# A change to a kernel

A Trainium2 kernel in Tile for eight cores. Each change is traced through the code before it is run; then its result is given, and at the end why.

## The inputs

From the reference program:

~~~python
kernel_name = 'mk_cond_resid_d1_seqx_r2_73e926'
_drawn_inputs = setup_float32
def setup_float32(seed: int=0):
    np.random.seed(seed)
    _w = jnp.asarray
    def _rec_inputs():
        import jax
        import jax.numpy as jnp
        _rk = jax.random.key(0)
        x = 0.0001044 + 1 * jax.random.normal(jax.random.fold_in(_rk, 1), (16, 512, 512), jnp.float32)
        _lenS = 512 - jax.random.randint(jax.random.fold_in(_rk, 7), (16,), 0, max(1, 512 // 4) + 1, jnp.int32)
        _lenS2 = 512 - jax.random.randint(jax.random.fold_in(_rk, 8), (16,), 0, max(1, 512 // 4) + 1, jnp.int32)
        cond_1024 = 0.00141218 + 0.997886 * jax.random.normal(jax.random.fold_in(_rk, 11), (16, 512), jnp.float32)
        return (x, cond_1024)
    x, cond_1024 = _rec_inputs()
    def _L0_cond_setup():
        import jax, jax.numpy as jnp
        import numpy as np
        B, T, C = (64, 256, 512)
        key = jax.random.key(0)
        ks = jax.random.split(key, 17)
        s_in = 1.0 / np.sqrt(C)
        def lin(kw, kb, fan_in):
            s = 1.0 / np.sqrt(fan_in)
            W = jax.random.uniform(kw, (C, fan_in), jnp.float32, -s, s)
            b = jax.random.uniform(kb, (C,), jnp.float32, -s, s)
            return (W, b)
        Wxz, bxz = lin(ks[0], ks[1], C)
        Whz, bhz = lin(ks[2], ks[3], C)
        Wxr, bxr = lin(ks[4], ks[5], C)
        Whr, bhr = lin(ks[6], ks[7], C)
        Wxh, bxh = lin(ks[8], ks[9], C)
        Whh, bhh = lin(ks[10], ks[11], C)
        Whq, bhq = lin(ks[12], ks[13], C)
        X = jax.random.normal(ks[14], (B, T, C), jnp.float32)
        h0 = jax.random.normal(ks[15], (B, C), jnp.float32)
        return {'X': X, 'h0': h0, 'Wxz': Wxz, 'bxz': bxz, 'Whz': Whz, 'bhz': bhz, 'Wxr': Wxr, 'bxr': bxr, 'Whr': Whr, 'bhr': bhr, 'Wxh': Wxh, 'bxh': bxh, 'Whh': Whh, 'bhh': bhh, 'Whq': Whq, 'bhq': bhq}
    _L0_cond_all = _L0_cond_setup()
    _L0_cond_in = {k: v for k, v in _L0_cond_all.items() if k in ('Wxz', 'bxz', 'Whz', 'bhz', 'Wxr', 'bxr', 'Whr', 'bhr', 'Wxh', 'bxh', 'Whh', 'bhh', 'Whq', 'bhq')}
    del _L0_cond_all
    return {'x': x, 'cond_1024': cond_1024, 'L0_cond_Wxz': _L0_cond_in['Wxz'], 'L0_cond_bxz': _L0_cond_in['bxz'], 'L0_cond_Whz': _L0_cond_in['Whz'], 'L0_cond_bhz': _L0_cond_in['bhz'], 'L0_cond_Wxr': _L0_cond_in['Wxr'], 'L0_cond_bxr': _L0_cond_in['bxr'], 'L0_cond_Whr': _L0_cond_in['Whr'], 'L0_cond_bhr': _L0_cond_in['bhr'], 'L0_cond_Wxh': _L0_cond_in['Wxh'], 'L0_cond_bxh': _L0_cond_in['bxh'], 'L0_cond_Whh': _L0_cond_in['Whh'], 'L0_cond_bhh': _L0_cond_in['bhh'], 'L0_cond_Whq': _L0_cond_in['Whq'], 'L0_cond_bhq': _L0_cond_in['bhq']}
def setup_float32(seed=0):
    import zlib
    import numpy as np
    out = dict(_drawn_inputs(seed))
    spreads = {}
    factors = {'cond_1024': 3.353,
     'L0_cond_bxz': 22.801,
     'L0_cond_Whz': 4.098,
     'L0_cond_bhz': 24.378,
     'L0_cond_Wxr': 8.0,
     'L0_cond_bxr': 200.0,
     'L0_cond_Whr': 8.0,
     'L0_cond_bhr': 200.0,
     'L0_cond_bxh': 4.701,
     'L0_cond_bhh': 4.614}
    for name, (base, spread) in spreads.items():
        noise = np.random.default_rng([zlib.crc32(name.encode()), seed]).standard_normal(out[name].shape)
        drawn = base * np.exp(spread * noise) if base else spread * noise
        out[name] = jnp.asarray(drawn.astype(out[name].dtype))
    for name, factor in factors.items():
        out[name] = (out[name] * factor).astype(out[name].dtype)
    return out
def setup_inputs():
    return {k: jnp.asarray(v).astype(jnp.bfloat16) for k, v in setup_float32(0).items()}
~~~

## The kernel

This version passes the check below.

~~~python
from concourse import bass, mybir
import concourse.tile as tile
BF = mybir.dt.bfloat16
F32 = mybir.dt.float32
AF = mybir.ActivationFunctionType
ALU = mybir.AluOpType
T, C = 512, 512
S = 10
L = 48
W = 32
M = W + L
NB = 2
NC = S * NB
G = 6
NT = L // G
ROWS = G * NC
P = "L0_cond_"
GATES = ("r", "z", "h")
def input_shard_spec():
    ax = ("core_a", "core_b", "hbm")
    return {"x": (ax, None, None), "cond_1024": (ax, None)}
def kernel(tc, ins, outs):
    nc = tc.nc
    x, cond, out = ins["x"], ins["cond_1024"], outs[0]
    XB = T * C
    def rows_of(t, b, t0):
        return bass.AP(t, b * XB + t0 * C, [[L * C, S], [C, G], [1, C]])
    with (
        tc.sbuf_pool(name="const", bufs=1) as cp,
        tc.sbuf_pool(name="work", bufs=3) as wk,
        tc.psum_pool(name="ps", bufs=1) as ps,
    ):
        ident = cp.tile([128, 128], BF, name="ident")
        nc.gpsimd.memset(ident[:], 1.0)
        nc.gpsimd.affine_select(
            out=ident[:], in_=ident[:], compare_op=ALU.is_equal, fill=0.0, base=0,
            pattern=[[-1, 128]], channel_multiplier=1,
        )
        ones = cp.tile([1, 128], BF, name="ones")
        nc.gpsimd.memset(ones[:], 1.0)
        small = cp.tile([32, 128], BF, name="small")
        rowof = {}
        for i, n in enumerate(("bxr", "bhr", "bxz", "bhz", "bxh", "bhh")):
            nc.sync.dma_start(out=small[4 * i:4 * i + 4, :], in_=ins[P + n].rearrange("(a p) -> a p", p=128))
            rowof[n] = 4 * i
        nc.sync.dma_start(out=small[24:32, :], in_=cond.rearrange("b (a p) -> b a p", p=128))
        xn = []
        for i in range(NT):
            t = cp.tile([128, C], BF, name=f"xn{i}")
            xn.append(t)
        xe = cp.tile([64, C], BF, name="xe")
        def load_x(i):
            for b in range(NB):
                nc.sync.dma_start(out=xn[i][60 * b:60 * b + 60, :], in_=rows_of(x, b, G * i))
        wnat = {}
        def load_w(n):
            t = cp.tile([128, 4, C], BF, name="wn_" + n)
            nc.sync.dma_start(out=t[:], in_=ins[P + n].rearrange("(a p) c -> p a c", p=128))
            wnat[n] = t
        for i in range(4):
            load_x(i)
        load_w("Wxr")
        load_w("Wxz")
        load_w("Wxh")
        load_w("Whr")
        load_w("Whz")
        load_w("Whh")
        for i in range(4, NT):
            load_x(i)
        for b in range(NB):
            nc.sync.dma_start(out=xe[W * b:W * b + W, :], in_=x[b, L * S:T, :])
        load_w("Whq")
        bq = cp.tile([1, C], BF, name="bq")
        nc.sync.dma_start(out=bq[:], in_=ins[P + "bhq"].rearrange("(a c) -> a c", a=1))
        xy = []
        for g in range(NT):
            t = cp.tile([128, C], BF, name=f"xy{g}")
            for b in range(NB):
                nc.sync.dma_start(out=t[60 * b:60 * b + 60, :], in_=rows_of(x, b, W + G * g))
            xy.append(t)
        xy0 = cp.tile([64, C], BF, name="xyA")
        for b in range(NB):
            nc.sync.dma_start(out=xy0[W * b:W * b + W, :], in_=x[b, 0:W, :])
        TAGS = ["pr0", "pr1", "pz", "ph0", "ph1", "q0", "q1", "q2"]
        rot = [0]
        def ps_any(shape, dt, among=TAGS):
            tag = among[rot[0] % len(among)]
            rot[0] += 1
            return ps.tile(shape, dt, tag=tag, name="pst")
        ev = [0]
        def evac(o, i):
            ev[0] += 1
            if ev[0] % 2:
                nc.vector.tensor_copy(o, i)
            else:
                nc.scalar.activation(o, i, AF.Copy)
        pt = ps_any([128, 32], BF)
        nc.tensor.transpose(pt[:], small[:], ident[0:32, 0:32])
        bias = cp.tile([128, 3, 4], F32, name="bias")
        for i in range(3):
            tmpb = wk.tile([128, 4], F32, tag="tmpb", name="tmpb")
            nc.vector.tensor_copy(tmpb[:], pt[:, 8 * i:8 * i + 4])
            nc.vector.tensor_tensor(bias[:, i, :], tmpb[:], pt[:, 8 * i + 4:8 * i + 8], op=ALU.add)
        H = [wk.tile([128, 2, NC], BF, tag=f"H{h}", name=f"H{h}") for h in range(2)]
        for h in range(2):
            nc.vector.memset(H[h][:], 0.0)
            nc.vector.tensor_copy(
                H[h][:, :, 0:NB].rearrange("p a b -> p b a"),
                pt[:, 24:32].rearrange("p (b a) -> p b a", b=NB)[:, :, 2 * h:2 * h + 2],
            )
        wT = {}
        def trans_w(n, among=TAGS):
            t = cp.tile([128, 4, C], BF, name="wT_" + n)
            wT[n] = t
            for q in range(2):
                p2 = ps_any([128, 2, C], BF, among)
                for kk in range(2):
                    k = 2 * q + kk
                    for a in range(4):
                        nc.tensor.transpose(p2[:, kk, 128 * a:128 * a + 128], wnat[n][:, a, 128 * k:128 * k + 128], ident[:])
                evac(t[:, 2 * q:2 * q + 2, :], p2[:])
        xT = {}
        def trans_x(i, among=TAGS):
            src, rows = (xn[i], ROWS) if i < NT else (xe, 64)
            t = cp.tile([128, 4, rows], BF, name=f"xT{i}")
            xT[i] = t
            p2 = ps_any([128, 4, 128], BF, among)
            for k in range(4):
                nc.tensor.transpose(p2[:, k, 0:rows], src[0:rows, 128 * k:128 * k + 128], ident[0:rows, 0:rows])
            evac(t[:], p2[:, :, 0:rows])
        xp = {g: cp.tile([128, L, 4, NC + NB], BF, name="xp_" + g) for g in GATES}
        def proj(g, m, tiles, among=TAGS):
            gi = GATES.index(g)
            n = "Wx" + g
            if tiles[0] < NT:
                pp = ps_any([128, len(tiles), G, S, NB], F32, among)
                for a, i in enumerate(tiles):
                    for k in range(4):
                        nc.tensor.matmul(
                            pp[:, a],
                            wT[n][:, k, 128 * m:128 * m + 128],
                            xT[i][:, k, :].rearrange("p (b k j) -> p j k b", k=S, j=G),
                            start=(k == 0), stop=(k == 3),
                        )
                o = xp[g][:, G * tiles[0]:G * tiles[0] + G * len(tiles), m, 0:NC]
                src = pp[:].rearrange("p a j k b -> p (a j) (k b)")
            else:
                pp = ps_any([128, W, NB], F32, among)
                for k in range(4):
                    nc.tensor.matmul(
                        pp[:], wT[n][:, k, 128 * m:128 * m + 128], xT[NT][:, k, :].rearrange("p (b j) -> p j b", b=NB),
                        start=(k == 0), stop=(k == 3),
                    )
                o = xp[g][:, 0:W, m, NC:NC + NB]
                src = pp[:]
            ev[0] += 1
            if ev[0] % 2:
                nc.vector.tensor_scalar(o, src, bias[:, gi, m:m + 1], None, op0=ALU.add)
            else:
                nc.scalar.activation(o, src, AF.Identity, bias=bias[:, gi, m:m + 1])
        for i in range(4):
            trans_x(i)
        for g in GATES:
            trans_w("Wx" + g)
        for g in GATES:
            trans_w("Wh" + g)
            for m in range(4):
                proj(g, m, [0, 1, 2, 3])
        Q = ["q0", "q1", "q2"]
        fill = {}
        def later(step, f, *a):
            fill.setdefault(step, []).append((f, a))
        for i in range(4, 9):
            later(i - 3, trans_x, i, Q)
        n = 0
        for g in GATES:
            for m in range(4):
                later(6 + n, proj, g, m, [4, 5, 6, 7], Q)
                later(24 + n, proj, g, m, [8], Q)
                n += 1
        later(20, trans_w, "Whq", Q)
        hist = [cp.tile([128, 4, NB, S, G], BF, name=f"hist{g}") for g in range(NT)]
        hist0 = cp.tile([128, 4, NB, W], BF, name="histA")
        recv = [cp.tile([128, 8, C], BF, name=f"recv{g}") for g in range(NT)]
        recv0 = cp.tile([64, 8, C], BF, name="recvA")
        every = [list(range(8))]
        def emit_y(g):
            rows = ROWS if g >= 0 else 64
            hs = hist[g][:].rearrange("p a b k j -> p a (b k j)") if g >= 0 else hist0[:].rearrange("p a b j -> p a (b j)")
            xs = xy[g] if g >= 0 else xy0
            py = ps_any([128, C], F32, Q)
            nc.tensor.matmul(py[0:rows, :], ones[:, 0:rows], bq[:], start=True, stop=False)
            for k in range(4):
                nc.tensor.matmul(py[0:rows, :], hs[:, k, :], wT["Whq"][:, k, :], start=False, stop=(k == 3))
            y = cp.tile([rows, C], BF, name=f"y{g}")
            for q in range(4):
                sl = slice(128 * q, 128 * q + 128)
                nc.vector.tensor_tensor(y[:, sl], py[0:rows, sl], xs[0:rows, sl], op=ALU.add)
            rc = recv[g] if g >= 0 else recv0
            recv_sem = cc.sems[g + 1]
            inc = cc.remote_dma_broadcast_einops(rc[0:rows], y[:], remote_sem=recv_sem, repeat="R p f -> S p R f")
            cc.wait_inc(recv_sem, inc, acquire=[rc[0:rows]])
            for r in range(8):
                for b in range(NB):
                    if g >= 0:
                        nc.sync.dma_start(out=rows_of(out, NB * r + b, W + G * g), in_=rc[60 * b:60 * b + 60, r, :])
                    else:
                        nc.sync.dma_start(out=out[NB * r + b, 0:W, :], in_=rc[W * b:W * b + W, r, :])
        with tc.collective(
            replica_groups=every, sems=NT + 1,
            shared_outs=[recv0[:]] + [r[0:ROWS] for r in recv],
        ) as cc:
            def step(j):
                nonlocal H
                c, off = (j, 0) if j < L else (j - L, NB)
                xin = lambda g, lo, hi: xp[g][:, c, lo:hi, off:off + NC]
                pr = [ps.tile([128, 2, NC], F32, tag=f"pr{h}", name="pr") for h in range(2)]
                pz = ps.tile([128, 4, NC], F32, tag="pz", name="pz")
                ph = [ps.tile([128, 2, NC], F32, tag=f"ph{h}", name="ph") for h in range(2)]
                def seed(pt_, g, lo, hi):
                    nc.tensor.matmul(pt_[:], ident[:], xin(g, lo, hi), start=True, stop=False)
                def mm(pt_, n, ml, m, k, src):
                    nc.tensor.matmul(
                        pt_[:, ml, :], wT[n][:, k, 128 * m:128 * m + 128], src[k // 2][:, k % 2, :],
                        start=False, stop=(k == 3 and ml == pt_.shape[1] - 1),
                    )
                for h in range(2):
                    seed(pr[h], "r", 2 * h, 2 * h + 2)
                seed(pz, "z", 0, 4)
                for h in range(2):
                    seed(ph[h], "h", 2 * h, 2 * h + 2)
                for kh in range(2):
                    for m in range(4):
                        for k in (2 * kh, 2 * kh + 1):
                            mm(pr[m // 2], "Whr", m % 2, m, k, H)
                R, RH, Z, Zc, ZH, TT, A, Hn = [], [], [], [], [], [], [], []
                for h in range(2):
                    r_ = wk.tile([128, 2, NC], BF, tag=f"R{h}", name="R")
                    nc.scalar.activation(r_[:], pr[h][:], AF.Sigmoid)
                    rh = wk.tile([128, 2, NC], BF, tag=f"RH{h}", name="RH")
                    nc.vector.tensor_tensor(rh[:], r_[:], H[h][:], op=ALU.mult)
                    RH.append(rh)
                for kh in range(2):
                    for m in range(4):
                        for k in (2 * kh, 2 * kh + 1):
                            mm(pz, "Whz", m, m, k, H)
                z_ = wk.tile([128, 4, NC], BF, tag="Z", name="Z")
                nc.scalar.activation(z_[:], pz[:], AF.Sigmoid)
                zc = wk.tile([128, 4, NC], BF, tag="Zc", name="Zc")
                nc.vector.tensor_scalar(zc[:], z_[:], -1.0, 1.0, op0=ALU.mult, op1=ALU.add)
                zh = wk.tile([128, 4, NC], BF, tag="ZH", name="ZH")
                for h in range(2):
                    nc.vector.tensor_tensor(zh[:, 2 * h:2 * h + 2], z_[:, 2 * h:2 * h + 2], H[h][:], op=ALU.mult)
                for kh in range(2):
                    for m in range(4):
                        for k in (2 * kh, 2 * kh + 1):
                            mm(ph[m // 2], "Whh", m % 2, m, k, RH)
                for h in range(2):
                    t_ = wk.tile([128, 2, NC], BF, tag=f"T{h}", name="T")
                    nc.scalar.activation(t_[:], ph[h][:], AF.Tanh)
                    a_ = wk.tile([128, 2, NC], BF, tag=f"A{h}", name="A")
                    nc.vector.tensor_tensor(a_[:], t_[:], zc[:, 2 * h:2 * h + 2], op=ALU.mult)
                    hn = wk.tile([128, 2, NC], BF, tag=f"H{h}", name="Hn")
                    nc.vector.tensor_tensor(hn[:], a_[:], zh[:, 2 * h:2 * h + 2], op=ALU.add)
                    Hn.append(hn)
                H = Hn
                for h in range(2):
                    if j < W:
                        nc.gpsimd.tensor_copy(hist0[:, 2 * h:2 * h + 2, :, j], H[h][:, :, 0:NB])
                    else:
                        g, jj = divmod(j - W, G)
                        nc.gpsimd.tensor_copy(
                            hist[g][:, 2 * h:2 * h + 2, :, :, jj],
                            H[h][:].rearrange("p a (k b) -> p a b k", b=NB),
                        )
            for j in range(M):
                for f, a in fill.get(j, ()):
                    f(*a)
                step(j)
                if j == W + 2:
                    emit_y(-1)
                if j >= W and (j - W) % G == G - 1:
                    emit_y((j - W) // G)
~~~

## The check

Each version is built for the chip and then run in the instruction-level simulator with its race detector on. The run must end, and the outputs must be finite and agree with the reference within bounds. A version can fail by a data race, a semaphore race, a deadlock, NaN or inf, wrong values, a read of memory that it has not written, or a refusal by the build. The simulator fills memory that was never written with NaN and refuses most reads of bytes that still belong to an earlier tile. Tile gives a tile its slot at its first write; tiles of one tag take their slots in the order in which the code first writes them, while other ready work may be reordered; a deadlock over slots is found when the kernel is built.

## Change 1, to the kernel above

~~~diff
--- before.py
+++ after.py
@@ -36,64 +36,61 @@
             out=ident[:], in_=ident[:], compare_op=ALU.is_equal, fill=0.0, base=0,
             pattern=[[-1, 128]], channel_multiplier=1,
         )
-        ones = cp.tile([1, 128], BF, name="ones")
-        nc.gpsimd.memset(ones[:], 1.0)
+        sel = cp.tile([128, 128], BF, name="sel")
+        nc.gpsimd.affine_select(
+            out=sel[:], in_=ident[:], compare_op=ALU.not_equal, fill=1.0, base=-ROWS,
+            pattern=[[0, 128]], channel_multiplier=1,
+        )
+        xn = [cp.tile([128, C], BF, name=f"xn{i}") for i in range(NT)]
+        xe = cp.tile([64, C], BF, name="xe")
         small = cp.tile([32, 128], BF, name="small")
-        rowof = {}
-        for i, n in enumerate(("bxr", "bhr", "bxz", "bhz", "bxh", "bhh")):
-            nc.sync.dma_start(out=small[4 * i:4 * i + 4, :], in_=ins[P + n].rearrange("(a p) -> a p", p=128))
-            rowof[n] = 4 * i
-        nc.sync.dma_start(out=small[24:32, :], in_=cond.rearrange("b (a p) -> b a p", p=128))
-        xn = []
-        for i in range(NT):
-            t = cp.tile([128, C], BF, name=f"xn{i}")
-            xn.append(t)
-        xe = cp.tile([64, C], BF, name="xe")
-        def load_x(i):
+        wnat = {}
+        def load_x(eng, i):
             for b in range(NB):
-                nc.sync.dma_start(out=xn[i][60 * b:60 * b + 60, :], in_=rows_of(x, b, G * i))
-        wnat = {}
+                eng.dma_start(out=xn[i][60 * b:60 * b + 60, :], in_=rows_of(x, b, G * i))
         def load_w(n):
             t = cp.tile([128, 4, C], BF, name="wn_" + n)
             nc.sync.dma_start(out=t[:], in_=ins[P + n].rearrange("(a p) c -> p a c", p=128))
             wnat[n] = t
-        for i in range(4):
-            load_x(i)
-        load_w("Wxr")
-        load_w("Wxz")
-        load_w("Wxh")
-        load_w("Whr")
-        load_w("Whz")
-        load_w("Whh")
-        for i in range(4, NT):
-            load_x(i)
+        load_x(nc.scalar, 0)
+        for i, n in enumerate(("bxr", "bhr", "bxz", "bhz", "bxh", "bhh")):
+            nc.scalar.dma_start(out=small[4 * i:4 * i + 4, :], in_=ins[P + n].rearrange("(a p) -> a p", p=128))
+        nc.scalar.dma_start(out=small[24:32, :], in_=cond.rearrange("b (a p) -> b a p", p=128))
+        for n in ("Wxr", "Wxz", "Wxh", "Whr", "Whz", "Whh"):
+            load_w(n)
+        for i in range(1, NT):
+            load_x(nc.sync, i)
         for b in range(NB):
             nc.sync.dma_start(out=xe[W * b:W * b + W, :], in_=x[b, L * S:T, :])
         load_w("Whq")
-        bq = cp.tile([1, C], BF, name="bq")
-        nc.sync.dma_start(out=bq[:], in_=ins[P + "bhq"].rearrange("(a c) -> a c", a=1))
+        bhq = ins[P + "bhq"].rearrange("(a c) -> a c", a=1)
+        xyA = cp.tile([128, C], BF, name="xyA")
+        nc.gpsimd.memset(xyA[:], 0.0)
+        for b in range(NB):
+            nc.sync.dma_start(out=xyA[W * b:W * b + W, :], in_=x[b, 0:W, :])
+        nc.sync.dma_start(out=xyA[ROWS:ROWS + 1, :], in_=bhq)
         xy = []
         for g in range(NT):
             t = cp.tile([128, C], BF, name=f"xy{g}")
             for b in range(NB):
                 nc.sync.dma_start(out=t[60 * b:60 * b + 60, :], in_=rows_of(x, b, W + G * g))
+            nc.sync.dma_start(out=t[ROWS:ROWS + 1, :], in_=bhq)
             xy.append(t)
-        xy0 = cp.tile([64, C], BF, name="xyA")
-        for b in range(NB):
-            nc.sync.dma_start(out=xy0[W * b:W * b + W, :], in_=x[b, 0:W, :])
-        TAGS = ["pr0", "pr1", "pz", "ph0", "ph1", "q0", "q1", "q2"]
-        rot = [0]
-        def ps_any(shape, dt, among=TAGS):
-            tag = among[rot[0] % len(among)]
-            rot[0] += 1
+        TAGS = ["pr0", "pr1", "pz0", "pz1", "ph0", "ph1", "q0", "q1"]
+        Q = ["q0", "q1"]
+        rot = [0, 0]
+        def ps_any(shape, dt, q=False):
+            tags = Q if q else TAGS
+            tag = tags[rot[q] % len(tags)]
+            rot[q] += 1
             return ps.tile(shape, dt, tag=tag, name="pst")
         ev = [0]
-        def evac(o, i):
+        def evac(o, i, eng=None):
             ev[0] += 1
-            if ev[0] % 2:
+            if eng == "act" or (eng is None and ev[0] % 2):
+                nc.scalar.activation(o, i, AF.Copy)
+            else:
                 nc.vector.tensor_copy(o, i)
-            else:
-                nc.scalar.activation(o, i, AF.Copy)
         pt = ps_any([128, 32], BF)
         nc.tensor.transpose(pt[:], small[:], ident[0:32, 0:32])
         bias = cp.tile([128, 3, 4], F32, name="bias")
@@ -108,176 +105,217 @@
                 H[h][:, :, 0:NB].rearrange("p a b -> p b a"),
                 pt[:, 24:32].rearrange("p (b a) -> p b a", b=NB)[:, :, 2 * h:2 * h + 2],
             )
-        wT = {}
-        def trans_w(n, among=TAGS):
-            t = cp.tile([128, 4, C], BF, name="wT_" + n)
-            wT[n] = t
+        wT = {n: cp.tile([128, 4, C], BF, name="wT_" + n) for n in ("Wxr", "Wxz", "Wxh", "Whr", "Whz", "Whh", "Whq")}
+        def trans_w(n):
             for q in range(2):
-                p2 = ps_any([128, 2, C], BF, among)
+                p2 = ps_any([128, 2, C], BF)
                 for kk in range(2):
                     k = 2 * q + kk
                     for a in range(4):
                         nc.tensor.transpose(p2[:, kk, 128 * a:128 * a + 128], wnat[n][:, a, 128 * k:128 * k + 128], ident[:])
-                evac(t[:, 2 * q:2 * q + 2, :], p2[:])
-        xT = {}
-        def trans_x(i, among=TAGS):
+                evac(wT[n][:, 2 * q:2 * q + 2, :], p2[:])
+        def trans_w_part(n, k):
+            p2 = ps_any([128, C], BF, q=True)
+            for a in range(4):
+                nc.tensor.transpose(p2[:, 128 * a:128 * a + 128], wnat[n][:, a, 128 * k:128 * k + 128], ident[:])
+            return lambda: evac(wT[n][:, k, :], p2[:], "act")
+        xT = [cp.tile([128, 4, ROWS if i < NT else 64], BF, name=f"xT{i}") for i in range(NT + 1)]
+        def trans_x(i, q=True):
             src, rows = (xn[i], ROWS) if i < NT else (xe, 64)
-            t = cp.tile([128, 4, rows], BF, name=f"xT{i}")
-            xT[i] = t
-            p2 = ps_any([128, 4, 128], BF, among)
+            p2 = ps_any([128, 4, 128], BF, q=q)
             for k in range(4):
                 nc.tensor.transpose(p2[:, k, 0:rows], src[0:rows, 128 * k:128 * k + 128], ident[0:rows, 0:rows])
-            evac(t[:], p2[:, :, 0:rows])
+            return lambda: evac(xT[i][:], p2[:, :, 0:rows], "act")
         xp = {g: cp.tile([128, L, 4, NC + NB], BF, name="xp_" + g) for g in GATES}
-        def proj(g, m, tiles, among=TAGS):
+        def proj(g, m, i, q=True):
             gi = GATES.index(g)
             n = "Wx" + g
-            if tiles[0] < NT:
-                pp = ps_any([128, len(tiles), G, S, NB], F32, among)
-                for a, i in enumerate(tiles):
-                    for k in range(4):
-                        nc.tensor.matmul(
-                            pp[:, a],
-                            wT[n][:, k, 128 * m:128 * m + 128],
-                            xT[i][:, k, :].rearrange("p (b k j) -> p j k b", k=S, j=G),
-                            start=(k == 0), stop=(k == 3),
-                        )
-                o = xp[g][:, G * tiles[0]:G * tiles[0] + G * len(tiles), m, 0:NC]
-                src = pp[:].rearrange("p a j k b -> p (a j) (k b)")
+            if i < NT:
+                pp = ps_any([128, G, S, NB], F32, q=q)
+                mv = lambda k: xT[i][:, k, :].rearrange("p (b k j) -> p j k b", k=S, j=G)
+                o = xp[g][:, G * i:G * i + G, m, 0:NC]
+                src = pp[:].rearrange("p j k b -> p j (k b)")
             else:
-                pp = ps_any([128, W, NB], F32, among)
-                for k in range(4):
-                    nc.tensor.matmul(
-                        pp[:], wT[n][:, k, 128 * m:128 * m + 128], xT[NT][:, k, :].rearrange("p (b j) -> p j b", b=NB),
-                        start=(k == 0), stop=(k == 3),
-                    )
+                pp = ps_any([128, W, NB], F32, q=q)
+                mv = lambda k: xT[i][:, k, :].rearrange("p (b j) -> p j b", b=NB)
                 o = xp[g][:, 0:W, m, NC:NC + NB]
                 src = pp[:]
-            ev[0] += 1
-            if ev[0] % 2:
-                nc.vector.tensor_scalar(o, src, bias[:, gi, m:m + 1], None, op0=ALU.add)
-            else:
-                nc.scalar.activation(o, src, AF.Identity, bias=bias[:, gi, m:m + 1])
-        for i in range(4):
-            trans_x(i)
+            for k in range(4):
+                nc.tensor.matmul(pp[:], wT[n][:, k, 128 * m:128 * m + 128], mv(k), start=(k == 0), stop=(k == 3))
+            def fin(eng="act"):
+                if eng == "act":
+                    nc.scalar.activation(o, src, AF.Identity, bias=bias[:, gi, m:m + 1])
+                else:
+                    nc.vector.tensor_scalar(o, src, bias[:, gi, m:m + 1], None, op0=ALU.add)
+            return fin
+        trans_x(0, q=False)()
         for g in GATES:
             trans_w("Wx" + g)
+            for m in range(4):
+                proj(g, m, 0, q=False)("act" if m % 2 else "dve")
         for g in GATES:
             trans_w("Wh" + g)
-            for m in range(4):
-                proj(g, m, [0, 1, 2, 3])
-        Q = ["q0", "q1", "q2"]
-        fill = {}
-        def later(step, f, *a):
-            fill.setdefault(step, []).append((f, a))
-        for i in range(4, 9):
-            later(i - 3, trans_x, i, Q)
-        n = 0
-        for g in GATES:
-            for m in range(4):
-                later(6 + n, proj, g, m, [4, 5, 6, 7], Q)
-                later(24 + n, proj, g, m, [8], Q)
-                n += 1
-        later(20, trans_w, "Whq", Q)
-        hist = [cp.tile([128, 4, NB, S, G], BF, name=f"hist{g}") for g in range(NT)]
-        hist0 = cp.tile([128, 4, NB, W], BF, name="histA")
+        hist = [cp.tile([128, 4, 128], BF, name=f"hist{g}") for g in range(NT)]
+        histA = cp.tile([128, 4, 128], BF, name="histA")
+        for t in hist + [histA]:
+            nc.gpsimd.memset(t[:], 0.0)
         recv = [cp.tile([128, 8, C], BF, name=f"recv{g}") for g in range(NT)]
-        recv0 = cp.tile([64, 8, C], BF, name="recvA")
-        every = [list(range(8))]
-        def emit_y(g):
+        recvA = cp.tile([64, 8, C], BF, name="recvA")
+        yt = {g: cp.tile([ROWS if g >= 0 else 64, C], BF, name=f"y{g}") for g in range(-1, NT)}
+        def y_part(g, q4):
+            hs, xs = (hist[g], xy[g]) if g >= 0 else (histA, xyA)
             rows = ROWS if g >= 0 else 64
-            hs = hist[g][:].rearrange("p a b k j -> p a (b k j)") if g >= 0 else hist0[:].rearrange("p a b j -> p a (b j)")
-            xs = xy[g] if g >= 0 else xy0
-            py = ps_any([128, C], F32, Q)
-            nc.tensor.matmul(py[0:rows, :], ones[:, 0:rows], bq[:], start=True, stop=False)
+            sl = slice(128 * q4, 128 * q4 + 128)
+            py = ps_any([128, 128], F32, q=True)
+            nc.tensor.matmul(py[:], sel[0:ROWS + 1, :], xs[0:ROWS + 1, sl], start=True, stop=False)
             for k in range(4):
-                nc.tensor.matmul(py[0:rows, :], hs[:, k, :], wT["Whq"][:, k, :], start=False, stop=(k == 3))
-            y = cp.tile([rows, C], BF, name=f"y{g}")
-            for q in range(4):
-                sl = slice(128 * q, 128 * q + 128)
-                nc.vector.tensor_tensor(y[:, sl], py[0:rows, sl], xs[0:rows, sl], op=ALU.add)
-            rc = recv[g] if g >= 0 else recv0
-            recv_sem = cc.sems[g + 1]
-            inc = cc.remote_dma_broadcast_einops(rc[0:rows], y[:], remote_sem=recv_sem, repeat="R p f -> S p R f")
-            cc.wait_inc(recv_sem, inc, acquire=[rc[0:rows]])
+                nc.tensor.matmul(py[:], hs[:, k, :], wT["Whq"][:, k, sl], start=False, stop=(k == 3))
+            def fin(eng="act"):
+                if eng == "act":
+                    nc.scalar.activation(yt[g][:, sl], py[0:rows, :], AF.Copy)
+                else:
+                    nc.vector.tensor_copy(yt[g][:, sl], py[0:rows, :])
+                if q4 == 3:
+                    send_y(g)
+            return fin
+        def send_y(g):
+            rows = ROWS if g >= 0 else 64
+            rc = recv[g] if g >= 0 else recvA
+            sem = cc.sems[g + 1]
+            inc = cc.remote_dma_broadcast_einops(rc[0:rows], yt[g][:], remote_sem=sem, repeat="R p f -> S p R f")
+            cc.wait_inc(sem, inc, acquire=[rc[0:rows]])
+            engs = [nc.sync, nc.scalar] if g == NT - 1 else [nc.sync]
+            n = 0
             for r in range(8):
                 for b in range(NB):
+                    e = engs[n % len(engs)]
+                    n += 1
                     if g >= 0:
-                        nc.sync.dma_start(out=rows_of(out, NB * r + b, W + G * g), in_=rc[60 * b:60 * b + 60, r, :])
+                        e.dma_start(out=rows_of(out, NB * r + b, W + G * g), in_=rc[60 * b:60 * b + 60, r, :])
                     else:
-                        nc.sync.dma_start(out=out[NB * r + b, 0:W, :], in_=rc[W * b:W * b + W, r, :])
+                        e.dma_start(out=out[NB * r + b, 0:W, :], in_=rc[W * b:W * b + W, r, :])
+        fill = []
+        for i in range(1, NT + 1):
+            fill.append((6 * i - 8, True, trans_x, (i,)))
+            if i == 5:
+                for k in range(4):
+                    fill.append((0, True, trans_w_part, ("Whq", k)))
+            for g in GATES:
+                for m in range(4):
+                    fill.append((0, False, proj, (g, m, i)))
+        for g in range(-1, NT):
+            for q4 in range(4):
+                fill.append((W + G * (g + 1) + 1, False, y_part, (g, q4)))
+        def take(j, big):
+            for n, f in enumerate(fill[:1]):
+                if f[0] <= j and (big or not f[1]):
+                    fill.pop(n)
+                    return f[2](*f[3])
+            return None
+        st = {}
+        def xin(j, g, h):
+            c, off = (j, 0) if j < L else (j - L, NB)
+            return xp[g][:, c, 2 * h:2 * h + 2, off:off + NC]
+        def seeded(j, g, tag):
+            tiles = [ps.tile([128, 2, NC], F32, tag=f"{tag}{h}", name=tag) for h in range(2)]
+            for h in range(2):
+                nc.tensor.matmul(tiles[h][:], ident[:], xin(j, g, h), start=True, stop=False)
+            return tiles
+        def mms(pt2, n, ms, kh, src, last=False):
+            for m in ms:
+                for k in range(2):
+                    nc.tensor.matmul(
+                        pt2[m // 2][:, m % 2, :],
+                        wT[n][:, 2 * kh + k, 128 * m:128 * m + 128], src[:, k, :],
+                        start=False, stop=(last and k == 1 and m % 2 == 1),
+                    )
+        def half(tag, name):
+            return [wk.tile([128, 2, NC], BF, tag=f"{tag}{h}", name=name) for h in range(2)]
+        def step(j, H):
+            if j == 0:
+                pr = seeded(j, "r", "pr")
+                mms(pr, "Whr", range(4), 0, H[0])
+                mms(pr, "Whr", range(4), 1, H[1], last=True)
+            else:
+                pr, A, mode = st["pr"], st["A"], st["mode"]
+                if mode == 12:
+                    mms(pr, "Whr", (0, 1), 0, A[0])
+                    mms(pr, "Whr", (0, 1), 1, A[1], last=True)
+                    mms(pr, "Whr", (2, 3), 1, A[1])
+                    mms(pr, "Whr", (2, 3), 0, H[0], last=True)
+                else:
+                    mms(pr, "Whr", range(4), 1, A[1])
+                    mms(pr, "Whr", (0, 1), 0, H[0], last=True)
+                    mms(pr, "Whr", (2, 3), 0, H[0], last=True)
+            R, RH = half("R", "R"), half("RH", "RH")
+            for h in range(2):
+                nc.scalar.activation(R[h][:], pr[h][:], AF.Sigmoid)
+            for h in range(2):
+                nc.vector.tensor_tensor(RH[h][:], R[h][:], H[h][:], op=ALU.mult)
+            pz = seeded(j, "z", "pz")
+            for ms in ((0, 1), (2, 3)):
+                mms(pz, "Whz", ms, 0, H[0])
+                mms(pz, "Whz", ms, 1, H[1], last=True)
+            Z = wk.tile([128, 4, NC], BF, tag="Z", name="Z")
+            ZH = half("ZH", "ZH")
+            for h in range(2):
+                nc.scalar.activation(Z[:, 2 * h:2 * h + 2, :], pz[h][:], AF.Sigmoid)
+            for h in range(2):
+                nc.vector.tensor_tensor(ZH[h][:], Z[:, 2 * h:2 * h + 2, :], H[h][:], op=ALU.mult)
+            Zc = wk.tile([128, 4, NC], BF, tag="Zc", name="Zc")
+            nc.vector.tensor_scalar(Zc[:], Z[:], -1.0, 1.0, op0=ALU.mult, op1=ALU.add)
+            ph = seeded(j, "h", "ph")
+            mms(ph, "Whh", (0, 1), 0, RH[0])
+            mms(ph, "Whh", (2, 3), 0, RH[0])
+            mms(ph, "Whh", (0, 1), 1, RH[1], last=True)
+            mms(ph, "Whh", (2, 3), 1, RH[1], last=True)
+            late = st.pop("late", None)
+            if late:
+                late()
+            f6 = take(j, True)
+            if j + 1 < M:
+                st["pr"] = seeded(j + 1, "r", "pr")
+                st["mode"] = 8 if f6 else 12
+                if st["mode"] == 12:
+                    mms(st["pr"], "Whr", (0, 1), 0, ZH[0])
+                mms(st["pr"], "Whr", range(4), 1, ZH[1])
+            if f6:
+                st["late"] = take(j, False)
+            TT, A, Hn = half("T", "T"), half("A", "A"), half("H", "Hn")
+            for h in range(2):
+                nc.scalar.activation(TT[h][:], ph[h][:], AF.Tanh)
+            for h in range(2):
+                nc.vector.tensor_tensor(A[h][:], TT[h][:], Zc[:, 2 * h:2 * h + 2, :], op=ALU.mult)
+            for h in range(2):
+                nc.vector.tensor_tensor(Hn[h][:], A[h][:], ZH[h][:], op=ALU.add)
+            st["A"] = A
+            if f6:
+                f6()
+            for h in range(2):
+                if j < W:
+                    nc.gpsimd.tensor_copy(
+                        histA[:, 2 * h:2 * h + 2, 0:NB * W].rearrange("p a (b j) -> p a b j", b=NB)[:, :, :, j],
+                        Hn[h][:, :, 0:NB],
+                    )
+                else:
+                    g, jj = divmod(j - W, G)
+                    nc.gpsimd.tensor_copy(
+                        hist[g][:, 2 * h:2 * h + 2, 0:ROWS].rearrange("p a (b k j) -> p a b k j", b=NB, k=S)[:, :, :, :, jj],
+                        Hn[h][:].rearrange("p a (k b) -> p a b k", b=NB),
+                    )
+            return Hn
         with tc.collective(
-            replica_groups=every, sems=NT + 1,
-            shared_outs=[recv0[:]] + [r[0:ROWS] for r in recv],
+            replica_groups=[list(range(8))], sems=NT + 1,
+            shared_outs=[recvA[:]] + [r[0:ROWS] for r in recv],
         ) as cc:
-            def step(j):
-                nonlocal H
-                c, off = (j, 0) if j < L else (j - L, NB)
-                xin = lambda g, lo, hi: xp[g][:, c, lo:hi, off:off + NC]
-                pr = [ps.tile([128, 2, NC], F32, tag=f"pr{h}", name="pr") for h in range(2)]
-                pz = ps.tile([128, 4, NC], F32, tag="pz", name="pz")
-                ph = [ps.tile([128, 2, NC], F32, tag=f"ph{h}", name="ph") for h in range(2)]
-                def seed(pt_, g, lo, hi):
-                    nc.tensor.matmul(pt_[:], ident[:], xin(g, lo, hi), start=True, stop=False)
-                def mm(pt_, n, ml, m, k, src):
-                    nc.tensor.matmul(
-                        pt_[:, ml, :], wT[n][:, k, 128 * m:128 * m + 128], src[k // 2][:, k % 2, :],
-                        start=False, stop=(k == 3 and ml == pt_.shape[1] - 1),
-                    )
-                for h in range(2):
-                    seed(pr[h], "r", 2 * h, 2 * h + 2)
-                seed(pz, "z", 0, 4)
-                for h in range(2):
-                    seed(ph[h], "h", 2 * h, 2 * h + 2)
-                for kh in range(2):
-                    for m in range(4):
-                        for k in (2 * kh, 2 * kh + 1):
-                            mm(pr[m // 2], "Whr", m % 2, m, k, H)
-                R, RH, Z, Zc, ZH, TT, A, Hn = [], [], [], [], [], [], [], []
-                for h in range(2):
-                    r_ = wk.tile([128, 2, NC], BF, tag=f"R{h}", name="R")
-                    nc.scalar.activation(r_[:], pr[h][:], AF.Sigmoid)
-                    rh = wk.tile([128, 2, NC], BF, tag=f"RH{h}", name="RH")
-                    nc.vector.tensor_tensor(rh[:], r_[:], H[h][:], op=ALU.mult)
-                    RH.append(rh)
-                for kh in range(2):
-                    for m in range(4):
-                        for k in (2 * kh, 2 * kh + 1):
-                            mm(pz, "Whz", m, m, k, H)
-                z_ = wk.tile([128, 4, NC], BF, tag="Z", name="Z")
-                nc.scalar.activation(z_[:], pz[:], AF.Sigmoid)
-                zc = wk.tile([128, 4, NC], BF, tag="Zc", name="Zc")
-                nc.vector.tensor_scalar(zc[:], z_[:], -1.0, 1.0, op0=ALU.mult, op1=ALU.add)
-                zh = wk.tile([128, 4, NC], BF, tag="ZH", name="ZH")
-                for h in range(2):
-                    nc.vector.tensor_tensor(zh[:, 2 * h:2 * h + 2], z_[:, 2 * h:2 * h + 2], H[h][:], op=ALU.mult)
-                for kh in range(2):
-                    for m in range(4):
-                        for k in (2 * kh, 2 * kh + 1):
-                            mm(ph[m // 2], "Whh", m % 2, m, k, RH)
-                for h in range(2):
-                    t_ = wk.tile([128, 2, NC], BF, tag=f"T{h}", name="T")
-                    nc.scalar.activation(t_[:], ph[h][:], AF.Tanh)
-                    a_ = wk.tile([128, 2, NC], BF, tag=f"A{h}", name="A")
-                    nc.vector.tensor_tensor(a_[:], t_[:], zc[:, 2 * h:2 * h + 2], op=ALU.mult)
-                    hn = wk.tile([128, 2, NC], BF, tag=f"H{h}", name="Hn")
-                    nc.vector.tensor_tensor(hn[:], a_[:], zh[:, 2 * h:2 * h + 2], op=ALU.add)
-                    Hn.append(hn)
-                H = Hn
-                for h in range(2):
-                    if j < W:
-                        nc.gpsimd.tensor_copy(hist0[:, 2 * h:2 * h + 2, :, j], H[h][:, :, 0:NB])
-                    else:
-                        g, jj = divmod(j - W, G)
-                        nc.gpsimd.tensor_copy(
-                            hist[g][:, 2 * h:2 * h + 2, :, :, jj],
-                            H[h][:].rearrange("p a (k b) -> p a b k", b=NB),
-                        )
-            for j in range(M):
-                for f, a in fill.get(j, ()):
-                    f(*a)
-                step(j)
-                if j == W + 2:
-                    emit_y(-1)
-                if j >= W and (j - W) % G == G - 1:
-                    emit_y((j - W) // G)
+            E = mybir.EngineType
+            with tc.manual_schedule(engines={E.PE, E.Activation, E.DVE}):
+                for j in range(M):
+                    H = step(j, H)
+                if "late" in st:
+                    st.pop("late")()
+                n = 0
+                while fill:
+                    n += 1
+                    f = fill.pop(0)
+                    f[2](*f[3])("act" if n % 2 else "dve")
~~~

### Trace

1. Hunks, in order.
 - `ones` goes and `sel` [128,128] comes (Pool `affine_select` from `ident`).
 - `xn`, `xe`, `small` loads are reordered. `load_x` takes an engine, and tile 0 and the biases move to the scalar queue.
 - `bq` goes. `bhq` is copied into row 120 of `xyA` and of each `xy[g]`; `xyA` grows to 128 rows and is memset.
 - PSUM tags become pr0, pr1, pz0, pz1, ph0, ph1, q0, q1. `ps_any` keeps two rotations.
 - `trans_w_part`, `trans_x`, `proj` and `y_part` now emit only the PE part and return a closure for the evacuation.
 - The prologue projects only x tile 0 (positions 0..5).
 - `hist*` widen to 128 columns and are memset. `y_part` adds x and bias through `sel`.
 - The `fill` list and `take` replace `later`. `step` splits Whr·H into Whr·ZH + Whr·A.
 - The loop runs under `tc.manual_schedule` for PE, Activation and DVE.

2. `sel`: the predicate value is p − 120, since the pattern step is 0 and the channel multiplier is 1. `not_equal` keeps `ident` where p ≠ 120 and fills 1.0 on row 120. In `sel[0:ROWS + 1, :]` (121 rows), output row m < 120 gets xs[m] + xs[120]; rows 120 to 127 get only xs[120]. Row 120 is `bhq`. For `xyA`, rows 64 to 119 are zeroed by `nc.gpsimd.memset(xyA[:], 0.0)`. For `xy[g]`, rows 0..119 and 120 are written by the DMAs. Every byte read has a writer, which closes this.

3. PSUM: eight tags at one buffer make eight banks. The largest tile is `[128, 2, C]` in bf16, 2 × 512 × 2 = 2048 bytes, one bank exactly. The Trainium skill says a starting matmul clears the bits of the whole bank on the quadrants it writes. Each accumulating tile owns its bank and its only start is the seed over all 40 columns, so no group clears another.

4. SBUF: `bq` frees 1024 bytes. `hist` grows from 8 × 960 + 512 = 8192 to 9 × 1024 = 9216 bytes, so the growth is 1024, what `bq` frees. `sel` costs what `ones` reserved. Closed.

5. Algebra of the split in `step`. Is every product added once? In mode 12, blocks 0 and 1 get ZH[0], ZH[1], A[0], A[1]; blocks 2 and 3 get ZH[1], A[1], H[0]. In mode 8, all four get ZH[1], A[1], H[0]. Since H = A + ZH, both are complete. `st["mode"]` is set in the step that seeds the tile, so the next step uses the matching branch. The sums are right apart from rounding.

6. Weights in the prologue: `trans_w` evacuates inside itself, and `trans_x(0, q=False)()` calls its closure before the projections. So xT[0] and xp positions 0..5, all gates and blocks, are written before the loop. The extra `xp` columns (NC..NC+NB) come from item i = 8.

7. The `fill` order. For i = 1 the first entry is `(6 * i - 8, True, trans_x, (i,))` = (−2, True, trans_x, (1,)), followed by twelve `(0, False, proj, (g, m, 1))`, r0..r3, z0..z3, h0..h3. `take` looks at `fill[:1]` only, the head.

8. Step j = 0, by hand. `late` is None. `f6 = take(j, True)`: −2 ≤ 0, so trans_x(1) runs. It emits four transposes into a q0 tile and returns `lambda: evac(xT[i][:], p2[:, :, 0:rows], "act")`, not yet called. Next, pr of step 1 is seeded and mode is 8. Then `if f6: st["late"] = take(j, False)`: the head is now (0, False, proj, ("r", 0, 1)); 0 ≤ 0 and `not f[1]` hold, so it is popped and called.

9. Does that call read xT[1]? `mv = lambda k: xT[i][:, k, :]...` with i = 1 is the moving operand of `nc.tensor.matmul(pp[:], wT[n][:, k, ...], mv(k), ...)`, emitted at once. The only writer of xT[1] is the evacuation. It is issued later, at `if f6: f6()`, after the tanh, the A products and Hn. There is no earlier write: the list comprehension for `xT` only names the tiles, and the prologue fills xT[0] alone.

10. Could the framework turn this round? Dependencies come from program order of accesses: the matmul is a read before the write, so the write must follow it, not precede it. PE is also under `tc.manual_schedule`. So the matmuls of proj("r", 0, 1) read a tile without any written bytes, and without a slot yet since a tile gets one at its first write. This is certain on every schedule.

11. Is the same shape met later? The i = 1 projections proceed two a step: step 1 r1, r2; step 2 r3, z0; step 3 z1, z2; step 4 z3, h0; step 5 h1, h2; step 6 h3. h2 is the late item of step 5, so its `fin` runs at `late()` in step 6; h3's `fin` runs at the end of step 6. But step 6 has `ph = seeded(j, "h", "ph")` before both, reading `xp["h"][:, 6, 2:4, 0:20]`. Those positions are unwritten too: a second read before its write, in a tile that already has its slot.

12. q-bank reuse: step j puts f6 on q0 and late on q1. q0 is evacuated at the end of the step and q1 in step j + 1 before the next `take`. When no late item is taken the rotation shifts by one, but at most one tile is then outstanding and it has been evacuated. No slot cycle comes from these two tags.

13. Tail: `if "late" in st: st.pop("late")()` would call None if the last step took a first item and its late `take` returned nothing. The y entries are gated at W + 6(g + 1) + 1, and those of g = 7 at 32 + 48 + 1 = 81, above the last j = 79, so they are left for the final `while fill` loop. Whether the last late slot is empty depends on the backlog and comes after step 8's read in any case.

14. Receive side: each group has its own `cc.sems[g + 1]`, nine semaphores for nine groups, and its own `recv` buffer. `cc.wait_inc(sem, inc, acquire=...)` comes before the output DMAs. No sharing appears.

15. Weighing. The first and certain fault is the projection of x tile 1, which reads xT[1] in step 0 before its evacuation is issued. The h seed of step 6 on unwritten xp blocks 2 and 3 follows. The expected failure is a read of never-written memory. Because the tile has no slot at that read, the build might report it in another form, as a slot deadlock or a refusal; NaN would be the later symptom if the read went through.

Verdict before the run: it reads memory that it has not written, or goes out of bounds (chance of passing: 3 in 100).

### Result

The version read memory that it had not written, or went out of bounds.

~~~text
concourse.bass_interp.WorkerFailure: Worker process crashed during simulation: 1 (exit code 1), 2 (exit code 1), 3 (exit code 1), 4 (exit code 1), 5 (exit code 1), 6 (exit code 1), 7 (exit code 1), 8 (exit code 1)
Worker 1 raised RuntimeError: Attempt to read data for sbuf tensor xT1_222 (id: 48) accessed memory that's uninitialized
(The other workers' errors are in this exception's `raised`, and on stderr.)
~~~

## Trying a fix

Step 9 holds: `xT1_222` is xT[1], read by `proj("r", 0, 1)` in step 0 before its evacuation. Step 11's late `xp` writes are the same slip. A repair must take the late item after `f6()` and finish every projection before its seed.

~~~diff
--- before.py
+++ after.py
@@ -149,9 +149,11 @@
                     nc.vector.tensor_scalar(o, src, bias[:, gi, m:m + 1], None, op0=ALU.add)
             return fin
-        trans_x(0, q=False)()
+        for i in range(3):
+            trans_x(i, q=False)()
         for g in GATES:
             trans_w("Wx" + g)
             for m in range(4):
-                proj(g, m, 0, q=False)("act" if m % 2 else "dve")
+                for i in range(3):
+                    proj(g, m, i, q=False)("act" if m % 2 else "dve")
         for g in GATES:
             trans_w("Wh" + g)
@@ -196,6 +198,6 @@
                         e.dma_start(out=out[NB * r + b, 0:W, :], in_=rc[W * b:W * b + W, r, :])
         fill = []
-        for i in range(1, NT + 1):
-            fill.append((6 * i - 8, True, trans_x, (i,)))
+        for i in range(3, NT + 1):
+            fill.append((6 * i - 18, True, trans_x, (i,)))
             if i == 5:
                 for k in range(4):
@@ -280,6 +282,4 @@
                     mms(st["pr"], "Whr", (0, 1), 0, ZH[0])
                 mms(st["pr"], "Whr", range(4), 1, ZH[1])
-            if f6:
-                st["late"] = take(j, False)
             TT, A, Hn = half("T", "T"), half("A", "A"), half("H", "Hn")
             for h in range(2):
@@ -292,4 +292,5 @@
             if f6:
                 f6()
+                st["late"] = take(j, False)
             for h in range(2):
                 if j < W:
~~~

Each `xT` evacuation now precedes its readers. Tiles 0 to 2 cover positions 0..17. Tiles 3 to 8 finish in steps 6, 13, 24, 31, 38 and 45, before their first seeds at 17, 23, 29, 35, 41 and 47. SBUF is unchanged and the two q banks still alternate. The risk is a hidden fault in the manual order, the output tail or the build; the counted schedule leaves that risk moderate. Chance of passing: 83 in 100.

The patched version passed the check.

Taking the late item after `f6()` is one repair and not the only one: taking no late item in a step whose first item is a `trans_x` would also put each `xT` write ahead of its readers (not run). The run confirms the patch as a whole, in the simulator and not on a chip. It cures the fault. It gives up part of the spreading: x tiles 1 and 2 are transposed and projected in the prologue, and the gate `6 * i - 18` never binds. No run tested one hunk alone. The tail's `if "late" in st:` would still call None if step 79 took a first item alone; its queue does not.

## Why change 1 failed

Dependencies follow the order in which the code writes accesses, so a read written ahead of its only writer gets no edge from it. `trans_x` returns its evacuation as a closure, and the write exists only once that closure is called.

The first kernel's `trans_x` evacuated inside itself, before any `proj` of that tile. A chip would multiply whatever bytes stood there, so it is harmed (not run).

The trace in hindsight. Steps 8 and 9 decided it.

Step 3 is false in "its only start is the seed over all 40 columns": `proj` tiles start at k == 0 over 120 or 64 columns and `y_part` tiles over 128; its conclusion stands.

Step 13's "comes after step 8's read in any case" holds for the order of emission only: calling None would stop the tracing before any read is simulated, so it would be the failure seen. The result settles that this did not happen.

Step 15's doubt about a build refusal is settled: the simulator ran and met the read.

Step 11's second fault recounts correctly, though no run shows it alone. The patched version lacks it: positions 6 to 17 are projected in the prologue, and each later tile is finished before its first seed.

To carry over. When a change splits a helper into an immediate part and a deferred evacuation, check that nothing emitted between the two parts reads the deferred output, starting with the first loop trip.
